# A change to a kernel

A Trainium2 kernel in raw Bass. Each change is traced through the code before it is run; then its result is given, and at the end why.

## The inputs

The reference program's inputs, by name, type and shape:

~~~text
x: float32 [6250, 64]
src: int32 [200000]
dst: int32 [200000]
edge_attr_64: float32 [200000, 64]
edge_weight: float32 [200000]
L0_gnn_weights: float32 [5]
L0_gnn_Wgcn: float32 [64, 64]
L0_gnn_bgcn: float32 [64]
L0_gnn_Wsage_s: float32 [64, 64]
L0_gnn_Wsage_n: float32 [64, 64]
L0_gnn_bsage: float32 [64]
L0_gnn_gin_eps: float32 []
L0_gnn_Wgin: float32 [64, 64]
L0_gnn_bgin: float32 [64]
L0_gnn_Wgc1: float32 [64, 64]
L0_gnn_Wgc2: float32 [64, 64]
L0_gnn_bgc: float32 [64]
L0_gnn_Wedge: float32 [64, 64]
L0_gnn_bedge: float32 [64]
~~~

## The kernel

This version passes the check below. Lines that stand in the diff are not repeated here, as marked.

~~~python
from contextlib import ExitStack
import concourse.bass as bass
import numpy as np
from concourse import mybir
F32 = mybir.dt.float32
BF16 = mybir.dt.bfloat16
I32 = mybir.dt.int32
U32 = mybir.dt.uint32
ALU = mybir.AluOpType
ACT = mybir.ActivationFunctionType
AX = mybir.AxisListType
P = 128
N, D = 6250, 64
E = 200000
TILES = 8
# ... lines 16 to 25 stand in the diff
SUMS = NPAD + WINDOW
TROW = D + 4
BLOCK = 3 * D + TROW
DEG_CHUNKS = 2
FAR = 1.0e6
EPS = 1e-5
GROUP = 7
assert CHUNKS == STEPS * UNROLL and NT % GROUP == 0 and UNROLL == 2 * DEG_CHUNKS
def build(nc, x, src, dst, edge_attr, edge_weight, mix, Wgcn, bgcn, Wsage_s, Wsage_n, bsage,
          gin_eps, Wgin, bgin, Wgc1, Wgc2, bgc, Wedge, bedge, out):
    ctx = ExitStack()
    with ctx:
        def sb(name, shape, dt=F32):
            return ctx.enter_context(nc.sbuf_tensor(name, shape, dt))
        def pb(name, shape):
            return ctx.enter_context(nc.psum_tensor(name, shape, F32))
        def sem(name):
            return ctx.enter_context(nc.semaphore(name))
        table = nc.dram_tensor("node_table", [NPAD, TROW], F32, kind="Internal").ap()
        LOW, HIGH = P, CHUNKS - P
        groups = ((0, P), (1, HIGH))
# ... lines 47 to 59 stand in the diff
        unfit_any = sb("unfit_any", [P, 1])
        fits = sb("fits", [P, 1])
        base = sb("base", [P, 2])
        base_row = sb("base_row", [1, CHUNKS], I32)
        passes = sb("passes", [1, 1], I32)
        e_src = sb("e_src", [P, CHUNKS, TILES], U32)
        e_dst = sb("e_dst", [P, CHUNKS, TILES])
        e_win = sb("e_win", [P, CHUNKS, TILES], BF16)
        e_tmp = sb("e_tmp", [P, CHUNKS, TILES])
        e_w = sb("e_w", [P, CHUNKS, TILES])
        w_parts = sb("w_parts", [P, CHUNKS, TILES, 4], BF16)
# ... lines 71 to 81 stand in the diff
        inv_root = sb("inv_root", [P, NT])
        inv_count = sb("inv_count", [P, NT])
        table_sb = sb("table_sb", [P, NT, TROW])
        idx = sb("idx", [P, UNROLL, TILES], U32)
        wroot = sb("wroot", [P, UNROLL, TILES])
        sums = sb("sums", [P, 2, SUMS])
        xT = area[0:D + 1, :]
        W_in = sb("W_in", [P, 7, D])
        b_in = sb("b_in", [D + 1, 5, D])
        mix_sb = sb("mix_sb", [P, 5])
        eps_sb = sb("eps_sb", [P, 1])
# ... lines 93 to 111 stand in the diff
        dve_chain, pass_step = sem("dve_chain"), sem("pass_step")
        pool_chain = sem("pool_chain")
# ... lines 114 to 125 stand in the diff
        wroot_ready, summed_in = sem("wroot_ready"), sem("summed_in")
        feat_ready = sem("feat_ready")
        chunk_product = sem("chunk_product")
        added = sem("added")
        weights_mixed = sem("weights_mixed")
        out_product, out_taken = sem("out_product"), sem("out_taken")
# ... lines 132 to 153 stand in the diff
            cut = full - full % 16
            v = t[0:full * NT, :].rearrange("(p t) d -> p t d", t=NT)
            rest = N - full * NT
            return ((v[0:cut], rows[0:cut]), (v[cut:full], rows[cut:full]),
                    (t[full * NT:N, :].rearrange("(p t) d -> p t d", p=1), rows[full:full + 1, 0:rest]))
# ... lines 159 to 167 stand in the diff
                sp.dma_start(to, of).then_inc(x_loaded, 16)
            sp.wait_ge(table_ready, 1)
            sp.dma_start(table.rearrange("(p t) d -> p (t d)", p=P),
                         table_sb[:, :, :].rearrange("p t d -> p (t d)")).then_inc(table_stored, 16)
            sp.wait_ge(base_stored, 1)
            n_pass = sp.value_load(passes[0:1, 0:1], min_val=1, max_val=WINDOWS)
            with sp.Fori(0, n_pass) as v:
                with sp.Fori(0, STEPS) as i:
                    for u in range(UNROLL):
                        c = i * UNROLL + u
                        start = c * CHUNK
                        if u == UNROLL - 1:
                            start = nc.s_assert_within(start - (c // (CHUNKS - 1)) * ((CHUNKS - 1) * CHUNK - LAST_START),
                                                       min_val=0, max_val=LAST_START,
                                                       skip_runtime_bounds_check_because="the last chunk is moved back")
                        sp.wait_ge(feat_ready, v * CHUNKS + c + 1)
# ... lines 184 to 210 stand in the diff
            with pool.Fori(0, n_pass) as v:
                with pool.Fori(0, STEPS) as i:
                    for u in range(UNROLL):
                        it = v * CHUNKS + i * UNROLL + u
                        pool.wait_ge(staged, it + 1)
                        pool.wait_ge(chunk_product, it + 1)
                        pool.sem_inc(gathers_begun, 1)
                        for j in range(TILES):
                            nc.gpsimd.indirect_dma_start(
                                out=feat[:, u, j, 3 * D:BLOCK], out_offset=None, in_=table,
                                in_offset=bass.IndirectOffsetOnAxis(ap=idx[:, u, j:j + 1], axis=0),
# ... lines 222 to 228 stand in the diff
                    act.dma_start(W_in[half * D:(half + 1) * D, k, :], W).then_inc(small_loaded, 16)
            for k, b in enumerate((bgcn, bsage, bgin, bgc, bedge)):
# ... lines 231 to 239 stand in the diff
                        step = v * 2 * STEPS + i * 2 + s
                        act.wait_ge(deg_product, step + 1)
                        nc.scalar.copy(w_stage[:, s], w_parts[:, bass.ds(i * UNROLL + s * DEG_CHUNKS, DEG_CHUNKS)]
                                       ).then_inc(w_staged, 1)
            act.wait_ge(root_in, 1)
            nc.scalar.activation(deg_root[:], deg_max[:, :, 0], ACT.Sqrt).then_inc(root_out, 1)
            for q in range(XFLIPS):
# ... lines 247 to 264 stand in the diff
            def link(ins):
# ... lines 266 to 287 stand in the diff
            dve.wait_ge(unfit_counted, 1)
# ... lines 289 to 315 stand in the diff
            dve.wait_ge(w_split, 1)
            n_pass = dve.value_load(passes[0:1, 0:1], min_val=1, max_val=WINDOWS)
            def window(v, count):
                nc.vector.tensor_scalar(e_tmp[:], e_dst[:], win_off[:, 0:1], -1.0, ALU.subtract, ALU.max).then_inc(pass_step, 1)
                dve.wait_ge(pass_step, count + v * 3 + 1)
                nc.vector.tensor_scalar(e_win[:], e_tmp[:], float(WINDOW), None, ALU.min).then_inc(pass_step, 1)
# ... lines 322 to 348 stand in the diff
            dve.wait_ge(deg_nodes, 1)
            nc.vector.tensor_scalar(deg_max[:], misc_ps[:, 0:2 * NT].rearrange("p (t k) -> p t k", k=2), 1.0, None,
                                    ALU.max).then_inc(root_in, 1)
            dve.wait_ge(root_in, 1)
            link(nc.vector.reciprocal(inv_count[:], deg_max[:, :, 1]))
            dve.wait_ge(root_out, 1)
            link(nc.vector.reciprocal(inv_root[:], deg_root[:]))
# ... lines 356 to 361 stand in the diff
                return nc.vector.tensor_scalar(to, of, by, None, ALU.mult)
# ... lines 363 to 375 stand in the diff
            link(plus(W_node[D:D + 1], b_in[D:D + 1, 2], mix_sb[D:D + 1, 2:3]))
            nc.vector.tensor_tensor(out=W_node[lo], in0=W_node[lo], in1=ident[lo, 0:D], op=ALU.add)
            link(plus(W_node[D:D + 1], b_in[D:D + 1, 3], mix_sb[D:D + 1, 3:4]))
            link(plus(W_node[D:D + 1], b_in[D:D + 1, 4], mix_sb[D:D + 1, 4:5]))
            dve.sem_inc(weights_mixed, 1)
            link(nc.vector.memset(win_off[:], 0.0))
# ... lines 382 to 387 stand in the diff
                        turn = v * STEPS + i + 1
                        w = e_w[:, c].unsqueeze(2).to_broadcast([P, TILES, D])
                        dve.wait_ge(chunk_product, it + 1)
                        nc.vector.tensor_tensor(
                            out=hot[:, u], in0=e_win[:, c].unsqueeze(2).to_broadcast([P, TILES, WINDOW]),
                            in1=iota_b[:, :].unsqueeze(1).to_broadcast([P, TILES, WINDOW]), op=ALU.is_equal)
                        dve.wait_ge(gathered[u], turn * (16 * TILES))
                        xs = feat[:, u, :, 3 * D:4 * D]
                        nc.vector.tensor_tensor(out=wroot[:, u], in0=e_w[:, c], in1=feat[:, u, :, 4 * D],
                                                op=ALU.mult).then_inc(wroot_ready, 1)
                        dve.wait_ge(attr_loaded[u], turn * 16)
                        nc.vector.tensor_tensor(out=attr[:, u], in0=attr[:, u], in1=xs, op=ALU.add).then_inc(summed_in, 1)
                        nc.vector.tensor_tensor(out=feat[:, u, :, 2 * D:3 * D], in0=xs, in1=w, op=ALU.mult)
                        dve.wait_ge(wroot_ready, it + 1)
                        nc.vector.tensor_tensor(out=feat[:, u, :, D:2 * D], in0=xs,
                                                in1=wroot[:, u].unsqueeze(2).to_broadcast([P, TILES, D]), op=ALU.mult)
                        dve.wait_ge(summed_in, it + 1)
                        nc.vector.scalar_tensor_tensor(out=feat[:, u, :, 0:D], in0=attr[:, u], scalar=0.0, in1=w,
                                                       op0=ALU.max, op1=ALU.mult).then_inc(feat_ready, 1)
# ... lines 407 to 414 stand in the diff
                            "p (k n) -> p k n", k=2), op=ALU.add).then_inc(added, 1)
                    for u in range(UNROLL):
                        features(u)
# ... lines 418 to 452 stand in the diff
            for g, n in groups:
                last = nc.tensor.transpose(misc_ps[0:1, P + g * P:P + g * P + n], base[0:n, g:g + 1], ident[0:n, 0:n])
            last.then_inc(base_flipped, 1)
            q = 0
            for k, rows in enumerate((row_dst, row_w, row_src)):
                if k == 1:
                    pe.wait_ge(w_loaded, ROWS_LOADED)
# ... lines 460 to 470 stand in the diff
                        last.then_inc(flipped, 1)
            pe.wait_ge(base_stored, 1)
            n_pass = pe.value_load(passes[0:1, 0:1], min_val=1, max_val=WINDOWS)
            pe.sem_inc(deg_product, 2)
            with pe.Fori(0, n_pass) as v:
                with pe.Fori(0, STEPS) as i:
                    for s in range(2):
                        step = v * 2 * STEPS + i * 2 + s
                        pe.wait_ge(hot_b_ready, step + 1)
                        pe.wait_ge(w_staged, step + 1)
                        pe.wait_ge(deg_added, step * DEG_CHUNKS + 1)
# ... lines 482 to 488 stand in the diff
                last = nc.tensor.matmul(misc_ps[:, 2 * t:2 * t + 2], deg_sum[:, t:t + (P - 1) * NT + 1:NT], part_sel[:, :],
# ... lines 490 to 502 stand in the diff
                        it = v * CHUNKS + i * UNROLL + u
                        pe.wait_ge(feat_ready, it + 1 + UNROLL)
                        pe.wait_ge(added, it + 1)
                        for k in range(2):
                            for j in range(TILES):
                                last = nc.tensor.matmul(acc_ps[u % 2][:, k * WINDOW:(k + 1) * WINDOW],
                                                        feat[:, u, j, 2 * D * k:2 * D * (k + 1)], hot[:, u, j],
# ... lines 510 to 528 stand in the diff
          "L0_gnn_Wgc1", "L0_gnn_Wgc2", "L0_gnn_bgc", "L0_gnn_Wedge", "L0_gnn_bedge")
def kernel(**inputs):
    import concourse.bacc as bacc
    from concourse.bass_utils import run_bass_kernel_spmd
    nc = bacc.Bacc("TRN2", target_bir_lowering=False, num_devices=1)
    arrays, args = {}, []
    for name in INPUTS:
        a = np.ascontiguousarray(inputs[name])
        if a.ndim == 0 or name.endswith("gin_eps"):
            a = a.reshape(1, 1)
        arrays[f"in_{name}"] = a
        args.append(nc.dram_tensor(f"in_{name}", a.shape, mybir.dt.from_np(a.dtype), kind="ExternalInput").ap())
    out = nc.dram_tensor("out", (N, D), F32, kind="ExternalOutput").ap()
    build(nc, *args, out)
    return run_bass_kernel_spmd(nc, [arrays], core_ids=[0]).results[0]["out"]
~~~

## The check

Each version is built for the chip and then run in the instruction-level simulator with its race detector on. The run must end, and the outputs must be finite and agree with the reference within bounds. A version can fail by a data race, a semaphore race, a deadlock, NaN or inf, wrong values, a read of memory that it has not written, or a refusal by the build. The simulator fills memory that was never written with NaN and refuses most reads of bytes that still belong to an earlier tile.

## Change 1, to the kernel above

~~~diff
--- before.py
+++ after.py
@@ -16,10 +16,10 @@
 CHUNK = P * TILES
 CHUNKS = -(-E // CHUNK)
 LAST_START = E - CHUNK
-LAST_NEW = E - (CHUNKS - 1) * CHUNK
+LAST_OLD = (CHUNKS - 1) * CHUNK - LAST_START
 UNROLL = 4
 STEPS = CHUNKS // UNROLL
-WINDOW = 64
+WINDOW = 48
 WINDOWS = -(-N // WINDOW)
 NT = -(-N // P)
 NPAD = P * NT
@@ -47,13 +47,14 @@
         area = sb("area", [P, NPAD])
         raw_src, raw_dst = (area[:, k * 2 * CHUNK:(k + 1) * 2 * CHUNK].bitcast(I32).rearrange("p (g e) -> p g e", g=2)
                             for k in range(2))
+        row_src = area[:, 0:2 * CHUNK].rearrange("p (g e) -> p g e", g=2)
         row_w = area[:, 4 * CHUNK:6 * CHUNK].rearrange("p (g e) -> p g e", g=2)
         attr = sb("attr", [P, UNROLL, TILES, D])
         feat = sb("feat", [P, UNROLL, TILES, BLOCK])
         attr_flat, feat_flat = (t[:, :, :, :].rearrange("p u j b -> p (u j b)") for t in (attr, feat))
-        row_src, row_real = attr_flat[:, 0:CHUNK], attr_flat[:, CHUNK:2 * CHUNK]
         hot = sb("hot", [P, UNROLL, TILES, WINDOW])
-        row_dst = hot[:, :, :, :].rearrange("p u j n -> p (u j n)").rearrange("p (g e) -> p g e", g=2)
+        row_far = hot[:, :, :, :].rearrange("p u j n -> p (u j n)")[:, 0:CHUNK]
+        row_dst = attr_flat[:, 0:2 * CHUNK].rearrange("p (g e) -> p g e", g=2)
         least = sb("least", [P, 2])
         most = sb("most", [P, 2])
         unfit = sb("unfit", [P, 2])
@@ -71,11 +72,12 @@
         ident = sb("ident", [P, P])
         ones = sb("ones", [P, P])
         iota_b = sb("iota_b", [P, WINDOW], BF16)
+        iota_t = sb("iota_t", [P, WINDOW, DEG_CHUNKS * TILES], BF16)
         win_off = sb("win_off", [P, 1])
         part_sel = sb("part_sel", [4, 2])
         part_ones = sb("part_ones", [4, 2])
         w_stage = sb("w_stage", [P, 2, DEG_CHUNKS, TILES, 4], BF16)
-        hot_b = sb("hot_b", [P, 2, DEG_CHUNKS * TILES, WINDOW], BF16)
+        hot_b = sb("hot_b", [P, 2, WINDOW, DEG_CHUNKS * TILES], BF16)
         deg_sum = feat_flat[0:4, 0:SUMS]
         deg_max = sb("deg_max", [P, NT, 2])
         deg_root = sb("deg_root", [P, NT])
@@ -93,19 +95,19 @@
         eps_ln = sb("eps_ln", [P, 1])
         gin_scale = sb("gin_scale", [P, 1])
         W_node = sb("W_node", [D + 1, D])
-        W_low = sb("W_low", [P, 2, D])
-        W_high = sb("W_high", [P, 2, D])
+        W_pair = sb("W_pair", [P, 2, 2, D])
+        h_node = sb("h_node", [P, NT, D])
         h = feat_flat[:, 0:NT * D].rearrange("p (t d) -> p t d", d=D)
-        h_tmp = feat_flat[:, NT * D:(NT + 2 * GROUP) * D].rearrange("p (k t d) -> p k t d", k=2, d=D)
-        squares = attr_flat[:, 0:GROUP * D].rearrange("p (t d) -> p t d", d=D)
+        h_tmp = feat_flat[:, NT * D:(NT + 4 * GROUP) * D].rearrange("p (k t d) -> p k t d", k=4, d=D)
+        squares = attr_flat[:, 0:2 * GROUP * D].rearrange("p (s t d) -> p s t d", s=2, d=D)
         mean = sb("mean", [P, NT])
         var = sb("var", [P, NT])
-        acc_ps = [pb(f"acc_ps{i}", [P, 512]) for i in range(2)]
-        flip_ps = [pb(f"flip_ps{i}", [P, 512]) for i in range(2)]
-        misc_ps = pb("misc_ps", [P, 512])
-        node_ps, gcn_ps, sage_ps = (pb(n, [P, 512]) for n in ("node_ps", "gcn_ps", "sage_ps"))
+        psum = pb("psum", [P, 8 * 512])
+        bank = [psum[:, k * 512:(k + 1) * 512] for k in range(8)]
+        acc_ps, flip_ps, misc_ps, node_ps = bank[0:2], bank[2:4], bank[4], bank[5:7]
+        pair_ps = psum[:, :].rearrange("p (s k t c) -> p s k t c", s=2, k=2, c=2 * D)
         dst_loaded, src_loaded, w_loaded = sem("dst_loaded"), sem("src_loaded"), sem("w_loaded")
-        pad_dst, pad_src, pad_w, pad_x = (sem(f"pad_{n}") for n in ("dst", "src", "w", "x"))
+        far_ready, pad_x, zeroed = sem("far_ready"), sem("pad_x"), sem("zeroed")
         x_loaded, small_loaded = sem("x_loaded"), sem("small_loaded")
         consts = sem("consts")
         gathers_begun, windows_set = sem("gathers_begun"), sem("windows_set")
@@ -114,12 +116,14 @@
         unfit_ready, unfit_counted = sem("unfit_ready"), sem("unfit_counted")
         base_ready, base_flipped, base_stored = sem("base_ready"), sem("base_flipped"), sem("base_stored")
         rows_ready, flipped, flip_used = sem("rows_ready"), sem("flipped"), sem("flip_used")
-        w_split = sem("w_split")
+        dst_flip_used = sem("dst_flip_used")
+        w_high, w_split = sem("w_high"), sem("w_split")
         w_staged = sem("w_staged")
         hot_b_ready, deg_product, deg_added = sem("hot_b_ready"), sem("deg_product"), sem("deg_added")
         deg_nodes, root_in, root_out = sem("deg_nodes"), sem("root_in"), sem("root_out")
         table_ready, table_stored = sem("table_ready"), sem("table_stored")
         x_flipped, x_flip_used = sem("x_flipped"), sem("x_flip_used")
+        node_product, node_taken = sem("node_product"), sem("node_taken")
         staged = sem("staged")
         gathered = [sem(f"gathered{u}") for u in range(UNROLL)]
         attr_loaded = [sem(f"attr_loaded{u}") for u in range(UNROLL)]
@@ -132,22 +136,33 @@
         centred, squared, var_ready, root_ready = sem("centred"), sem("squared"), sem("var_ready"), sem("root_ready")
         out_ready, stored = sem("out_ready"), sem("stored")
         FLIPS = 3 * 2 * (TILES // 4)
+        DST_FLIPS = FLIPS // 3
         XFLIPS = -(-NT // 4)
         GROUPS = NT // GROUP
         block = ctx.enter_context(nc.Block())
+        flat_w, flat_tmp = (t[:, :, :].rearrange("p c j -> p (c j)") for t in (e_w, e_tmp))
+        parts = w_parts[:, :, :, :].rearrange("p c j k -> p (c j) k")
+        def flip_place(t, g, n, half):
+            return t[:, g * P:g * P + n, 4 * half:4 * half + 4].rearrange("p c j -> p j c")
+        def flip_of(q, n):
+            return flip_ps[(q - 1) % 2].rearrange("p (j c) -> p j c", j=4)[:, :, 0:n]
+        def first_windows(eng, i):
+            return nc.values_load_multi_w_load_instructions(
+                base_row[0:1, bass.ds(i * UNROLL, UNROLL)], engines=(eng.engine,), min_val=0, max_val=N - 1,
+                skip_runtime_bounds_check_because="destinations are nodes")[1]
         def window_at(first, v):
             return nc.s_assert_within(first + v * WINDOW, 0, NPAD,
                                       skip_runtime_bounds_check_because="first is 0 in all passes but the first")
         def rows_of(t, c0, c1):
             return t[c0 * CHUNK:c1 * CHUNK].rearrange("(c e) -> c e", e=CHUNK)
-        FULL = CHUNKS - 1 - P
-        FULL16 = FULL - FULL % 16
         def load_rows(eng, t, rows, loaded):
             eng.dma_start(rows[:, 0, :], rows_of(t, 0, P)).then_inc(loaded, 16)
-            eng.dma_start(rows[0:FULL16, 1, :], rows_of(t, P, P + FULL16)).then_inc(loaded, 16)
-            eng.dma_start(rows[FULL16:FULL, 1, :], rows_of(t, P + FULL16, P + FULL)).then_inc(loaded, 16)
-            eng.dma_start(rows[FULL:FULL + 1, 1, CHUNK - LAST_NEW:],
-                          t[E - LAST_NEW:E].rearrange("(a e) -> a e", a=1)).then_inc(loaded, 16)
+            full = CHUNKS - 1 - P
+            cut = full - full % 16
+            eng.dma_start(rows[0:cut, 1, :], rows_of(t, P, P + cut)).then_inc(loaded, 16)
+            eng.dma_start(rows[cut:full, 1, :], rows_of(t, P + cut, P + full)).then_inc(loaded, 16)
+            eng.dma_start(rows[full:full + 1, 1, :],
+                          t[LAST_START:E].rearrange("(a e) -> a e", a=1)).then_inc(loaded, 16)
         ROWS_LOADED = 4 * 16
         def node_rows(t, rows):
             full = N // NT
@@ -159,9 +174,7 @@
         X_LOADED = 3 * 16
         @block.sync
         def _(sp):
-            sp.wait_ge(pad_dst, 1)
             load_rows(sp, dst, raw_dst, dst_loaded)
-            sp.wait_ge(pad_src, 1)
             load_rows(sp, src, raw_src, src_loaded)
             sp.wait_ge(pad_x, 1)
             for of, to in node_rows(x, table_sb[:, :, 0:D]):
@@ -184,27 +197,47 @@
                         sp.dma_start(attr[:, u, :, :].rearrange("p j d -> p (j d)"),
                                      edge_attr[bass.ds(start, CHUNK), :].rearrange(
                                          "(p j) d -> p (j d)", p=P)).then_inc(attr_loaded[u], 16)
-            sp.wait_ge(out_ready, GROUPS)
-            for to, of in node_rows(out, h):
-                sp.dma_start(to, of).then_inc(stored, 16)
-            sp.wait_ge(stored, X_LOADED)
+            full, rest = N // NT, N % NT
+            cut, n_out = full - full % 16, 0
+            of_full = out[0:full * NT, :].rearrange("(p t) d -> p t d", t=NT)
+            of_last = out[full * NT:N, :].rearrange("(p t) d -> p t d", p=1)
+            for g in range(GROUPS):
+                sp.wait_ge(out_ready, g + 1)
+                t0, t1 = g * GROUP, (g + 1) * GROUP
+                for p0, p1 in ((0, cut), (cut, full)):
+                    sp.dma_start(of_full[p0:p1, t0:t1], h[p0:p1, t0:t1]).then_inc(stored, 16)
+                    n_out += 1
+                if t0 < rest:
+                    sp.dma_start(of_last[:, t0:min(t1, rest)], h[full:full + 1, t0:min(t1, rest)]).then_inc(stored, 16)
+                    n_out += 1
+            sp.wait_ge(stored, 16 * n_out)
         @block.gpsimd
         def _(pool):
-            nc.gpsimd.memset(raw_dst[:, 1, :], int(FAR)).then_inc(pad_dst, 1)
-            nc.gpsimd.memset(raw_src[:, 1, :], 0).then_inc(pad_src, 1)
+            nc.gpsimd.memset(table_sb[:], 0.0).then_inc(pad_x, 1)
+            nc.gpsimd.memset(row_far[:], 0.0).then_inc(pool_chain, 1)
+            pool.wait_ge(pool_chain, 1)
+            nc.gpsimd.affine_select(out=row_far[:, 0:LAST_OLD], in_=row_far[:, 0:LAST_OLD], compare_op=ALU.not_equal,
+                                    fill=FAR, base=-(HIGH - 1), pattern=[[0, LAST_OLD]],
+                                    channel_multiplier=1).then_inc(far_ready, 1)
             nc.gpsimd.iota(iota_b[:], [[1, WINDOW]], base=0, channel_multiplier=0,
+                           allow_small_or_imprecise_dtypes=True).then_inc(consts, 1)
+            nc.gpsimd.iota(iota_t[:], [[1, WINDOW], [0, DEG_CHUNKS * TILES]], base=0, channel_multiplier=0,
                            allow_small_or_imprecise_dtypes=True).then_inc(consts, 1)
             nc.gpsimd.memset(ident[:], 0.0).then_inc(pool_chain, 1)
             nc.gpsimd.memset(ones[:], 1.0).then_inc(consts, 1)
-            pool.wait_ge(pool_chain, 1)
+            pool.wait_ge(pool_chain, 2)
             nc.gpsimd.affine_select(out=ident[:], in_=ident[:], compare_op=ALU.not_equal, fill=1.0, base=0,
                                     pattern=[[-1, P]], channel_multiplier=1).then_inc(consts, 1)
             nc.gpsimd.memset(part_ones[:], 1.0).then_inc(pool_chain, 1)
-            pool.wait_ge(pool_chain, 2)
+            pool.wait_ge(pool_chain, 3)
             nc.gpsimd.affine_select(out=part_sel[:, 0:1], in_=part_ones[:, 0:1], compare_op=ALU.is_ge, fill=0.0,
                                     base=2, pattern=[[0, 1]], channel_multiplier=-1).then_inc(consts, 1)
             nc.gpsimd.affine_select(out=part_sel[:, 1:2], in_=part_ones[:, 1:2], compare_op=ALU.is_ge, fill=0.0,
                                     base=-3, pattern=[[0, 1]], channel_multiplier=1).then_inc(consts, 1)
+            nc.gpsimd.memset(w_parts[:, :, :, 3:4], 1.0).then_inc(zeroed, 1)
+            nc.gpsimd.memset(deg_sum[:], 0.0).then_inc(zeroed, 1)
+            nc.gpsimd.memset(sums[:], 0.0).then_inc(zeroed, 1)
+            nc.gpsimd.memset(W_pair[:], 0.0).then_inc(zeroed, 1)
             pool.wait_ge(table_stored, 16)
             pool.wait_ge(base_stored, 1)
             n_pass = pool.value_load(passes[0:1, 0:1], min_val=1, max_val=WINDOWS)
@@ -222,7 +255,6 @@
                             ).then_inc(gathered[u], 16)
         @block.scalar
         def _(act):
-            act.wait_ge(pad_w, 1)
             load_rows(act, edge_weight, row_w, w_loaded)
             for k, W in enumerate((Wgcn, Wsage_s, Wsage_n, Wgin, Wgc1, Wgc2, Wedge)):
                 for half in range(2):
@@ -231,9 +263,25 @@
                 act.dma_start(b_in[D:D + 1, k, :], b.rearrange("(a d) -> a d", a=1)).then_inc(small_loaded, 16)
             act.dma_start(mix_sb[:, :], mix.rearrange("(a k) -> a k", a=1).to_broadcast([P, 5])).then_inc(small_loaded, 16)
             act.dma_start(eps_sb[:, :], gin_eps.to_broadcast([P, 1])).then_inc(small_loaded, 16)
+            q = DST_FLIPS
+            for to in (e_w, e_src):
+                if to is e_src:
+                    act.wait_ge(src_loaded, ROWS_LOADED)
+                    for g, n in groups:
+                        nc.scalar.copy(row_src[0:n, g], raw_src[0:n, g]).then_inc(rows_ready, 1)
+                for g, n in groups:
+                    for half in range(TILES // 4):
+                        q += 1
+                        act.wait_ge(flipped, q)
+                        nc.scalar.copy(flip_place(to, g, n, half), flip_of(q, n)).then_inc(flip_used, 1)
+                if to is e_w:
+                    act.wait_ge(flip_used, q - DST_FLIPS)
+                    nc.scalar.copy(parts[:, :, 0], flat_w).then_inc(w_high, 1)
+            act.wait_ge(flip_used, FLIPS - DST_FLIPS)
             act.wait_ge(base_stored, 1)
             n_pass = act.value_load(passes[0:1, 0:1], min_val=1, max_val=WINDOWS)
             act.wait_ge(w_split, 1)
+            act.wait_ge(zeroed, 1)
             with act.Fori(0, n_pass) as v:
                 with act.Fori(0, STEPS) as i:
                     for s in range(2):
@@ -247,18 +295,22 @@
                 n = min(4, NT - 4 * q) * P
                 act.wait_ge(x_flipped, q + 1)
                 nc.scalar.copy(xT[0:D, 4 * P * q:4 * P * q + n], flip_ps[q % 2][0:D, 0:n]).then_inc(x_flip_used, 1)
+            for g in range(GROUPS):
+                act.wait_ge(node_product, g + 1)
+                nc.scalar.copy(h_node[:, g * GROUP:(g + 1) * GROUP],
+                               node_ps[g % 2][:, 0:GROUP * D].rearrange("p (t d) -> p t d", d=D)).then_inc(node_taken, 1)
             with act.Fori(0, n_pass) as v:
                 with act.Fori(0, STEPS) as i:
                     for u in range(UNROLL):
                         act.wait_ge(feat_ready, v * CHUNKS + i * UNROLL + u + 1)
                         nc.scalar.copy(idx[:, u], e_src[:, i * UNROLL + u]).then_inc(staged, 1)
             for g in range(GROUPS):
+                tiles = slice(g * GROUP, (g + 1) * GROUP)
                 act.wait_ge(centred, g + 1)
-                if g:
-                    act.wait_ge(var_ready, g)
-                nc.scalar.activation(squares[:], h[:, g * GROUP:(g + 1) * GROUP], ACT.Square).then_inc(squared, 1)
-            act.wait_ge(var_ready, GROUPS)
-            nc.scalar.activation(deg_root[:], var[:], ACT.Sqrt, bias=eps_ln[:], scale=1.0 / D).then_inc(root_ready, 1)
+                nc.scalar.activation(squares[:, g % 2], h[:, tiles], ACT.Square).then_inc(squared, 1)
+                act.wait_ge(var_ready, g + 1)
+                nc.scalar.activation(deg_root[:, tiles], var[:, tiles], ACT.Sqrt, bias=eps_ln[:], scale=1.0 / D
+                                     ).then_inc(root_ready, 1)
         @block.vector
         def _(dve):
             chain = [0]
@@ -266,22 +318,17 @@
                 chain[0] += 1
                 ins.then_inc(dve_chain, 1)
                 dve.wait_ge(dve_chain, chain[0])
-            nc.vector.memset(row_w[:, 1, :], 0.0).then_inc(pad_w, 1)
             dve.sem_inc(deg_added, DEG_CHUNKS + 1)
             dve.sem_inc(added, 2)
             dve.sem_inc(feat_ready, UNROLL)
-            nc.vector.memset(table_sb[:], 0.0).then_inc(pad_x, 1)
-            nc.vector.memset(deg_sum[:], 0.0)
-            nc.vector.memset(sums[:], 0.0)
             nc.vector.memset(eps_ln[:], EPS)
-            link(nc.vector.memset(w_parts[:], 1.0))
+            nc.vector.memset(least[:], 0.0)
+            link(nc.vector.memset(most[:], 0.0))
             dve.wait_ge(dst_loaded, ROWS_LOADED)
-            for g in range(2):
-                link(nc.vector.tensor_copy(row_dst[:, g], raw_dst[:, g]))
-                nc.vector.tensor_reduce(out=least[:, g:g + 1], in_=row_dst[:, g], axis=AX.X, op=ALU.min)
-                link(nc.vector.scalar_tensor_tensor(out=row_real[:], in0=row_dst[:, g], scalar=float(N), in1=row_dst[:, g],
-                                                    op0=ALU.is_lt, op1=ALU.mult))
-                link(nc.vector.tensor_reduce(out=most[:, g:g + 1], in_=row_real[:], axis=AX.X, op=ALU.max))
+            for g, n in groups:
+                nc.vector.tensor_reduce(out=least[0:n, g:g + 1], in_=raw_dst[0:n, g], axis=AX.X, op=ALU.min)
+                last = nc.vector.tensor_reduce(out=most[0:n, g:g + 1], in_=raw_dst[0:n, g], axis=AX.X, op=ALU.max)
+            link(last)
             link(nc.vector.tensor_tensor(out=unfit[:], in0=most[:], in1=least[:], op=ALU.subtract))
             link(nc.vector.tensor_scalar(unfit[:], unfit[:], WINDOW - 0.5, None, ALU.is_gt))
             nc.vector.tensor_reduce(out=unfit_any[:], in_=unfit[:], axis=AX.X, op=ALU.max).then_inc(unfit_ready, 1)
@@ -289,27 +336,20 @@
             link(nc.vector.tensor_scalar(fits[:], misc_ps[:, 0:1], 0.5, None, ALU.is_lt))
             nc.vector.tensor_scalar(passes[:], fits[0:1, :], 1.0 - WINDOWS, float(WINDOWS), ALU.mult, ALU.add)
             link(nc.vector.tensor_scalar(base[:], least[:], fits[:, 0:1], None, ALU.mult))
-            for g, n in groups:
-                last = nc.vector.tensor_scalar(row_dst[0:n, g], row_dst[0:n, g], base[0:n, g:g + 1], None, ALU.subtract)
-            last.then_inc(base_ready, 1)
+            nc.vector.tensor_scalar(row_dst[:, 0], raw_dst[:, 0], base[:, 0:1], None, ALU.subtract)
+            dve.wait_ge(far_ready, 1)
+            nc.vector.scalar_tensor_tensor(out=row_dst[0:HIGH, 1], in0=raw_dst[0:HIGH, 1], scalar=base[0:HIGH, 1:2],
+                                           in1=row_far[0:HIGH], op0=ALU.subtract, op1=ALU.add).then_inc(base_ready, 1)
             dve.wait_ge(base_flipped, 1)
             nc.vector.tensor_copy(base_row[:], misc_ps[0:1, P:P + CHUNKS]).then_inc(base_stored, 1)
-            dve.wait_ge(src_loaded, ROWS_LOADED)
             q = 0
-            for k, to in enumerate((e_dst, e_w, e_src)):
-                for g, n in groups:
-                    if k == 2:
-                        nc.vector.tensor_copy(row_src[0:n], raw_src[0:n, g]).then_inc(rows_ready, 1)
-                    for half in range(TILES // 4):
-                        q += 1
-                        dve.wait_ge(flipped, q)
-                        nc.vector.tensor_copy(
-                            to[:, g * P:g * P + n, 4 * half:4 * half + 4].rearrange("p c j -> p j c"),
-                            flip_ps[(q - 1) % 2][:, :].rearrange("p (j c) -> p j c", j=4)[:, :, 0:n]).then_inc(flip_used, 1)
-            dve.wait_ge(flip_used, FLIPS)
-            flat_w, flat_tmp = (t[:, :, :].rearrange("p c j -> p (c j)") for t in (e_w, e_tmp))
-            parts = w_parts[:, :, :, :].rearrange("p c j k -> p (c j) k")
-            link(nc.vector.tensor_copy(parts[:, :, 0], flat_w))
+            for g, n in groups:
+                for half in range(TILES // 4):
+                    q += 1
+                    dve.wait_ge(flipped, q)
+                    nc.vector.tensor_copy(flip_place(e_dst, g, n, half), flip_of(q, n)).then_inc(dst_flip_used, 1)
+            dve.wait_ge(dst_flip_used, DST_FLIPS)
+            dve.wait_ge(w_high, 1)
             link(nc.vector.tensor_tensor(out=flat_tmp, in0=flat_w, in1=parts[:, :, 0], op=ALU.subtract))
             link(nc.vector.tensor_copy(parts[:, :, 1], flat_tmp))
             nc.vector.tensor_tensor(out=parts[:, :, 2], in0=flat_tmp, in1=parts[:, :, 1], op=ALU.subtract).then_inc(w_split, 1)
@@ -322,27 +362,27 @@
                 nc.vector.tensor_scalar(win_off[:], win_off[:], float(WINDOW), None, ALU.add).then_inc(pass_step, 1)
                 dve.wait_ge(pass_step, count + v * 3 + 3)
                 dve.sem_inc(windows_set, 1)
-            dve.wait_ge(consts, 5)
+            dve.wait_ge(consts, 6)
             link(nc.vector.memset(win_off[:], 0.0))
+            dve.wait_ge(zeroed, 2)
             with dve.Fori(0, n_pass) as v:
                 window(v, 0)
                 with dve.Fori(0, STEPS) as i:
+                    firsts = first_windows(dve, i)
                     for s in range(2):
                         step = v * 2 * STEPS + i * 2 + s
                         dve.wait_ge(deg_product, step + 1)
                         tiles = e_win[:, bass.ds(i * UNROLL + s * DEG_CHUNKS, DEG_CHUNKS)].rearrange("p c j -> p (c j)")
                         nc.vector.tensor_tensor(
-                            out=hot_b[:, s], in0=tiles.unsqueeze(2).to_broadcast([P, DEG_CHUNKS * TILES, WINDOW]),
-                            in1=iota_b[:, :].unsqueeze(1).to_broadcast([P, DEG_CHUNKS * TILES, WINDOW]),
-                            op=ALU.is_equal).then_inc(hot_b_ready, 1)
+                            out=hot_b[:, s], in0=tiles.unsqueeze(1).to_broadcast([P, WINDOW, DEG_CHUNKS * TILES]),
+                            in1=iota_t[:, :, :], op=ALU.is_equal).then_inc(hot_b_ready, 1)
                     for s in range(2):
                         step = v * 2 * STEPS + i * 2 + s
                         dve.wait_ge(deg_product, step + 3)
                         for k in range(DEG_CHUNKS):
-                            c = i * UNROLL + s * DEG_CHUNKS + k
-                            at = dve.value_load(base_row[0:1, bass.ds(c, 1)], min_val=0, max_val=N - 1)
-                            to = deg_sum[:, bass.ds(window_at(at, v), WINDOW)]
-                            dve.wait_ge(deg_added, v * CHUNKS + c + DEG_CHUNKS + 1)
+                            u = s * DEG_CHUNKS + k
+                            to = deg_sum[:, bass.ds(window_at(firsts[u], v), WINDOW)]
+                            dve.wait_ge(deg_added, v * CHUNKS + i * UNROLL + u + DEG_CHUNKS + 1)
                             nc.vector.tensor_tensor(out=to, in0=to, in1=acc_ps[s][0:4, k * WINDOW:(k + 1) * WINDOW],
                                                     op=ALU.add).then_inc(deg_added, 1)
             link(nc.vector.memset(xT[D:D + 1, :], 1.0))
@@ -356,6 +396,7 @@
             dve.wait_ge(x_loaded, X_LOADED)
             nc.vector.tensor_copy(table_sb[:, :, D:D + 1], inv_root[:, :].unsqueeze(2)).then_inc(table_ready, 1)
             dve.wait_ge(small_loaded, 16 * 21)
+            dve.wait_ge(zeroed, 4)
             GCN, SAGE_S, SAGE_N, GIN, GC1, GC2, EDGE = range(7)
             lo, hi = slice(0, D), slice(D, P)
             def scaled(to, of, by):
@@ -363,13 +404,13 @@
             def plus(to, of, by):
                 return nc.vector.scalar_tensor_tensor(out=to, in0=of, scalar=by, in1=to, op0=ALU.mult, op1=ALU.add)
             link(nc.vector.tensor_scalar(gin_scale[:], eps_sb[:], 1.0, mix_sb[:, 2:3], ALU.add, ALU.mult))
-            scaled(W_low[lo, 0], W_in[lo, EDGE], mix_sb[lo, 4:5])
-            scaled(W_high[hi, 0], W_in[hi, GCN], mix_sb[hi, 0:1])
-            scaled(W_high[hi, 1], W_in[hi, SAGE_N], mix_sb[hi, 1:2])
-            scaled(W_low[lo, 1], W_in[lo, GIN], mix_sb[lo, 2:3])
+            scaled(W_pair[lo, 0, 0], W_in[lo, EDGE], mix_sb[lo, 4:5])
+            scaled(W_pair[hi, 0, 1], W_in[hi, GCN], mix_sb[hi, 0:1])
+            scaled(W_pair[hi, 1, 1], W_in[hi, SAGE_N], mix_sb[hi, 1:2])
+            scaled(W_pair[lo, 1, 0], W_in[lo, GIN], mix_sb[lo, 2:3])
             nc.vector.tensor_scalar(W_node[lo], W_in[lo, SAGE_S], mix_sb[lo, 1:2], None, ALU.mult)
             link(scaled(W_node[D:D + 1], b_in[D:D + 1, 0], mix_sb[D:D + 1, 0:1]))
-            plus(W_low[lo, 1], W_in[lo, GC2], mix_sb[lo, 3:4])
+            plus(W_pair[lo, 1, 0], W_in[lo, GC2], mix_sb[lo, 3:4])
             plus(W_node[lo], W_in[lo, GIN], gin_scale[lo])
             link(plus(W_node[D:D + 1], b_in[D:D + 1, 1], mix_sb[D:D + 1, 1:2]))
             plus(W_node[lo], W_in[lo, GC1], mix_sb[lo, 3:4])
@@ -382,6 +423,7 @@
             with dve.Fori(0, n_pass) as v:
                 window(v, n_pass * 3)
                 with dve.Fori(0, STEPS) as i:
+                    firsts = first_windows(dve, i)
                     def features(u):
                         c = i * UNROLL + u
                         it = v * CHUNKS + c
@@ -407,8 +449,7 @@
                     def add(u):
                         c = i * UNROLL + u
                         it = v * CHUNKS + c
-                        at = dve.value_load(base_row[0:1, bass.ds(c, 1)], min_val=0, max_val=N - 1)
-                        to = sums[:, :, bass.ds(window_at(at, v), WINDOW)]
+                        to = sums[:, :, bass.ds(window_at(firsts[u], v), WINDOW)]
                         dve.wait_ge(chunk_product, it + 1 + UNROLL)
                         dve.wait_ge(added, it + 2)
                         nc.vector.tensor_tensor(out=to, in0=to, in1=acc_ps[u % 2][:, 0:2 * WINDOW].rearrange(
@@ -418,35 +459,32 @@
                         if u:
                             add(u - 1)
                     add(UNROLL - 1)
+            def per_node(t, tiles):
+                return t[:, tiles].unsqueeze(2).to_broadcast([P, GROUP, D])
             for g in range(GROUPS):
-                tiles = slice(g * GROUP, (g + 1) * GROUP)
-                cols = GROUP * D
-                def per_node(t):
-                    return t[:, tiles].unsqueeze(2).to_broadcast([P, GROUP, D])
-                def ps(t):
-                    return t[:, 0:cols].rearrange("p (t d) -> p t d", d=D)
+                tiles, s = slice(g * GROUP, (g + 1) * GROUP), g % 2
+                relu_gcn, wx_sage = (pair_ps[:, s, k, 0:GROUP] for k in range(2))
+                t0, t1 = h_tmp[:, 2 * s], h_tmp[:, 2 * s + 1]
                 dve.wait_ge(out_product, g + 1)
-                nc.vector.tensor_tensor(out=h_tmp[:, 0], in0=ps(gcn_ps), in1=per_node(inv_root), op=ALU.mult)
-                link(nc.vector.tensor_tensor(out=h_tmp[:, 1], in0=ps(sage_ps), in1=per_node(inv_count), op=ALU.mult))
-                link(nc.vector.tensor_tensor(out=h_tmp[:, 0], in0=h_tmp[:, 0], in1=h_tmp[:, 1], op=ALU.add))
-                nc.vector.tensor_tensor(out=h[:, tiles], in0=ps(node_ps), in1=h_tmp[:, 0], op=ALU.add).then_inc(out_taken, 1)
+                nc.vector.tensor_tensor(out=t0, in0=relu_gcn[:, :, D:2 * D], in1=per_node(inv_root, tiles), op=ALU.mult)
+                nc.vector.tensor_tensor(out=t1, in0=wx_sage[:, :, D:2 * D], in1=per_node(inv_count, tiles), op=ALU.mult)
+                link(nc.vector.tensor_tensor(out=h[:, tiles], in0=relu_gcn[:, :, 0:D], in1=h_node[:, tiles], op=ALU.add))
+                link(nc.vector.tensor_tensor(out=t0, in0=t0, in1=t1, op=ALU.add))
+                nc.vector.tensor_tensor(out=h[:, tiles], in0=wx_sage[:, :, 0:D], in1=h[:, tiles], op=ALU.add).then_inc(out_taken, 1)
                 dve.wait_ge(out_taken, g + 1)
+                link(nc.vector.tensor_tensor(out=h[:, tiles], in0=h[:, tiles], in1=t0, op=ALU.add))
                 link(nc.vector.tensor_reduce(out=mean[:, tiles], in_=h[:, tiles], axis=AX.X, op=ALU.add))
                 link(nc.vector.tensor_scalar(mean[:, tiles], mean[:, tiles], 1.0 / D, None, ALU.mult))
-                nc.vector.tensor_tensor(out=h[:, tiles], in0=h[:, tiles], in1=per_node(mean), op=ALU.subtract).then_inc(centred, 1)
+                nc.vector.tensor_tensor(out=h[:, tiles], in0=h[:, tiles], in1=per_node(mean, tiles), op=ALU.subtract).then_inc(centred, 1)
                 dve.wait_ge(squared, g + 1)
-                nc.vector.tensor_reduce(out=var[:, tiles], in_=squares[:], axis=AX.X, op=ALU.add).then_inc(var_ready, 1)
-            dve.wait_ge(root_ready, 1)
-            link(nc.vector.reciprocal(var[:], deg_root[:]))
-            for g in range(GROUPS):
-                tiles = slice(g * GROUP, (g + 1) * GROUP)
-                nc.vector.tensor_tensor(out=h[:, tiles], in0=h[:, tiles],
-                                        in1=var[:, tiles].unsqueeze(2).to_broadcast([P, GROUP, D]),
-                                        op=ALU.mult).then_inc(out_ready, 1)
+                nc.vector.tensor_reduce(out=var[:, tiles], in_=squares[:, s], axis=AX.X, op=ALU.add).then_inc(var_ready, 1)
+                dve.wait_ge(root_ready, g + 1)
+                link(nc.vector.reciprocal(var[:, tiles], deg_root[:, tiles]))
+                nc.vector.tensor_tensor(out=h[:, tiles], in0=h[:, tiles], in1=per_node(var, tiles), op=ALU.mult).then_inc(out_ready, 1)
         @block.tensor
         def _(pe):
             pe.sem_inc(chunk_product, UNROLL)
-            pe.wait_ge(consts, 5)
+            pe.wait_ge(consts, 6)
             pe.wait_ge(unfit_ready, 1)
             nc.tensor.matmul(misc_ps[:, 0:1], ones[:], unfit_any[:], start=True, stop=True).then_inc(unfit_counted, 1)
             pe.wait_ge(base_ready, 1)
@@ -460,11 +498,13 @@
                 for g, n in groups:
                     if k == 2:
                         pe.wait_ge(rows_ready, g + 1)
-                    v = (rows[:, g] if k < 2 else rows[:, :]).rearrange("c (p j) -> c j p", j=TILES)
+                    v = rows[:, g].rearrange("c (p j) -> c j p", j=TILES)
                     for half in range(TILES // 4):
                         q += 1
-                        if q > 2:
-                            pe.wait_ge(flip_used, q - 2)
+                        if 2 < q <= DST_FLIPS + 2:
+                            pe.wait_ge(dst_flip_used, q - 2)
+                        elif q > DST_FLIPS + 2:
+                            pe.wait_ge(flip_used, q - 2 - DST_FLIPS)
                         for j in range(4):
                             last = nc.tensor.transpose(flip_ps[(q - 1) % 2][:, j * P:j * P + n],
                                                        v[0:n, 4 * half + j], ident[0:n, 0:n])
@@ -482,7 +522,7 @@
                         for k in range(DEG_CHUNKS):
                             for j in range(TILES):
                                 last = nc.tensor.matmul(acc_ps[s][0:4, k * WINDOW:(k + 1) * WINDOW], w_stage[:, s, k, j],
-                                                        hot_b[:, s, k * TILES + j], start=(j == 0), stop=(j == TILES - 1))
+                                                        hot_b[:, s, :, k * TILES + j], start=(j == 0), stop=(j == TILES - 1))
                         last.then_inc(deg_product, 1)
             pe.wait_ge(deg_added, n_pass * CHUNKS + DEG_CHUNKS + 1)
             for t in range(NT):
@@ -490,13 +530,23 @@
                                         start=True, stop=True)
             last.then_inc(deg_nodes, 1)
             pe.wait_ge(x_loaded, X_LOADED)
-            pe.wait_ge(flip_used, FLIPS)
+            pe.wait_ge(flip_used, FLIPS - DST_FLIPS)
             for q in range(XFLIPS):
                 if q >= 2:
                     pe.wait_ge(x_flip_used, q - 1)
                 for t in range(4 * q, min(4 * q + 4, NT)):
                     last = nc.tensor.transpose(flip_ps[q % 2][0:D, (t % 4) * P:(t % 4 + 1) * P], table_sb[:, t, 0:D], ident[:])
                 last.then_inc(x_flipped, 1)
+            pe.wait_ge(weights_mixed, 1)
+            pe.wait_ge(x_flip_used, XFLIPS)
+            for g in range(GROUPS):
+                if g >= 2:
+                    pe.wait_ge(node_taken, g - 1)
+                for n in range(GROUP):
+                    t = g * GROUP + n
+                    last = nc.tensor.matmul(node_ps[g % 2][:, n * D:(n + 1) * D], xT[:, t * P:(t + 1) * P], W_node[:, :],
+                                            start=True, stop=True)
+                last.then_inc(node_product, 1)
             with pe.Fori(0, n_pass) as v:
                 with pe.Fori(0, STEPS) as i:
                     for u in range(UNROLL):
@@ -510,19 +560,15 @@
                                                         start=(j == 0), stop=(j == TILES - 1))
                         last.then_inc(chunk_product, 1)
             pe.wait_ge(added, n_pass * CHUNKS + 2)
-            pe.wait_ge(weights_mixed, 1)
-            pe.wait_ge(x_flip_used, XFLIPS)
+            pe.wait_ge(node_taken, GROUPS)
             for g in range(GROUPS):
-                if g:
-                    pe.wait_ge(out_taken, g)
-                for n in range(GROUP):
-                    t, to = g * GROUP + n, slice(n * D, (n + 1) * D)
-                    nodes = slice(t, t + (P - 1) * NT + 1, NT)
-                    nc.tensor.matmul(node_ps[:, to], sums[0:D, 0, nodes], W_low[0:D, 0], start=True, stop=False)
-                    nc.tensor.matmul(node_ps[:, to], sums[0:D, 1, nodes], W_low[0:D, 1], start=False, stop=False)
-                    nc.tensor.matmul(node_ps[:, to], xT[:, t * P:(t + 1) * P], W_node[:, :], start=False, stop=True)
-                    nc.tensor.matmul(gcn_ps[:, to], sums[D:P, 0, nodes], W_high[D:P, 0], start=True, stop=True)
-                    last = nc.tensor.matmul(sage_ps[:, to], sums[D:P, 1, nodes], W_high[D:P, 1], start=True, stop=True)
+                if g >= 2:
+                    pe.wait_ge(out_taken, g - 1)
+                for k in range(2):
+                    for n in range(GROUP):
+                        t = g * GROUP + n
+                        last = nc.tensor.matmul(pair_ps[:, g % 2, k, n], sums[:, k, t:t + (P - 1) * NT + 1:NT],
+                                                W_pair[:, k].rearrange("p a d -> p (a d)"), start=True, stop=True)
                 last.then_inc(out_product, 1)
 INPUTS = ("x", "src", "dst", "edge_attr_64", "edge_weight", "L0_gnn_weights", "L0_gnn_Wgcn", "L0_gnn_bgcn",
           "L0_gnn_Wsage_s", "L0_gnn_Wsage_n", "L0_gnn_bsage", "L0_gnn_gin_eps", "L0_gnn_Wgin", "L0_gnn_bgin",
~~~

### Trace

1. The hunks in order.
 - Constants: `LAST_OLD` replaces `LAST_NEW`, `WINDOW` 64 to 48.
 - Buffers: `row_src` in `area`, `row_far` in `hot`, `row_dst` in `attr`; new `iota_t`; `hot_b` transposed; `W_pair`, `h_node`, four `h_tmp` slots, two `squares` slots; one `psum` tensor cut into banks.
 - Semaphores: `far_ready`, `zeroed`, `dst_flip_used`, `w_high`, `node_product`, `node_taken`; three pads gone.
 - Helpers and `load_rows`: last chunk loaded whole.
 - SP: per-group stores. Pool: memsets, `row_far`, `iota_t`. ACT: flips of `e_w` and `e_src`, `h_node` copies, per-group roots.
 - DVE: int32 reductions, four windows per load, paired output. PE: split flip waits, node products, paired matmuls.

2. Sizes. CHUNKS = 196, STEPS = 49, HIGH = 68, NT = 49, NPAD = 6272, SUMS = 6320, LAST_START = 198976, LAST_OLD = 199680 - 198976 = 704. `row_dst` needs 2048 of `attr_flat`'s 4*8*64 = 2048. `row_far` needs 1024 of `hot`'s 1536. `h_tmp` ends at 77*64 = 4928 of 8320, `squares` at 896. All fit.

3. SBUF bytes. area 25088, attr 8192, feat 33280, hot 6144, five e_ buffers 28224, w_parts 12544, table_sb 13328, sums 50560, h_node 12544 make 189904. The rest (ident, ones, iotas, hot_b, w_stage, weights, base_row, per-node vectors) adds about 13 KB, near 203 KB. The Trainium skill's SBUF page gives about 208 KiB, 212992 bytes, so about 10 KB remain.

4. Are unloaded rows read now that the pads are gone? full = 67, cut = 64: partitions 0..63, 64..66 and 67 are loaded, four DMAs, 64 = `ROWS_LOADED`. Reductions, conversions and transposes use `[0:n]` with n = 68. `least` and `most` are zeroed first, so `unfit[:]` reads finite rows. The slices cover it.

5. Are the last chunk's 704 repeated edges counted twice? `affine_select` has value p - 67, zero only at partition 67, where FAR goes into columns 0:704. Destinations become about 1e6, are clamped to 48, and miss iota 0..47. In multi-pass mode 1e6 - 6288 still clamps. `pool_chain` 1 orders the memset, and DVE waits on `far_ready`. The edge-attribute DMA already moves that chunk back, so rows agree.

6. WINDOW 48. Wide spans set `passes` to 131; the last window starts at 6240 and ends at 6288, below 6320. Accumulator slices are 0:48 and 48:96, and the 96 columns split with k=2. Values up to 48 are exact in bf16.

7. Pool counts. `consts`: iota_b, iota_t, ones, ident, two part_sel = 6, matching both waits of 6. `pool_chain`: row_far 1, ident 2, part_ones 3, each waited. `zeroed`: w_parts 1, deg_sum 2, sums 3, W_pair 4; ACT waits 1 before staging, DVE 2 before degrees and 4 before weights. Each core takes Pool instructions in sequence, so count n does cover the first n memsets. The memset of lane 3 of `w_parts` is disjoint from lanes 0, 1 and 2.

8. Flips. DST_FLIPS = 4. PE q=3,4 wait dst 1,2; q=5,6 wait dst 3,4; q=7 waits `flip_used` 1, which frees q=5's bank; q=12 waits 6. ACT starts at q=5 with bank (q-1)%2 = 0. After q=8 it waits `flip_used` 4, then writes `w_high`, which DVE waits for. Does in-place `row_src` lose data? Input and output have equal width and the same address, element by element, and PE waits `rows_ready`. `e_src` is complete at `flip_used` 8, awaited by ACT.

9. Reuse of aliases. SP loads `attr` only after `table_ready`, which follows `deg_nodes`; PE had read `row_dst` before that. The early `feat_ready` of 4 therefore opens nothing. `xT` over `area` is written after `deg_product` counts that PE makes after all flips. `hot` is rewritten by DVE, itself the reader of `row_far`, after its wait for `base_flipped`, which PE raises behind `base_ready`.

10. Degree phase. `hot_b[p,s,w,c]` compares tile c with w; the matmul reads `[:, s, :, k*8+j]`, 48 elements with step 16, matching `w_stage[:, s, k, j]`. `firsts[u]` covers base_row i*4..i*4+3, up to 195. `deg_added` starts at 3; c=0 waits 3, c=1 waits 4, c=195 waits 198. The load follows `w_split`, later on DVE than the `base_row` copy. The loader's return layout is not printed, and nothing shown contradicts `[1]`.

11. Node products. Seven groups use banks 5 and 6; g=2 waits `node_taken` 1, g=6 waits 5. ACT copies before staging; PE waits `weights_mixed`, which DVE raises before its main loop. No cycle forms: ACT needs only PE here, and DVE's main loop needs them later.

12. Output PSUM. s=0 is banks 0..3, s=1 banks 4..7, each k two banks. Slot n starts at 128n, so n=3 ends at 512 and no matmul crosses. PE first waits `added` 198 and `node_taken` 7, closing banks 0,1 and 5,6; banks 2,3 were closed by `x_flip_used`, bank 4 by DVE's read before its later `added` increments. g=2 waits `out_taken` 1, raised by the last PSUM read of group 0. The PSUM page's bank collision is thus excluded.

13. Algebra. Rows lo of k=0 hold edge sums and hi the GCN sums; k=1 holds weighted sums and the SAGE sums. `W_pair[lo,0,0]`, `[hi,0,1]`, `[lo,1,0]`, `[hi,1,1]` put low products in 0:D and high ones in D:2D; the zero blocks kill crossing. DVE scales the high parts by inv_root and inv_count and adds both low parts and `h_node`. Each tensor_tensor has at most one PSUM input.

14. Tail order on DVE. The link after the first `h` add covers the unlinked t0 and t1; t0's sum is linked; `out_taken` orders the next read of `h`. ACT squares group g after `centred`, and DVE waits `squared` before scaling. `squares` slot 0 is rewritten at g=2 after ACT has waited `var_ready` 2. `deg_root` and `var` slices are disjoint per group.

15. Stores. 14 DMAs plus one for t0 = 0, 7, 14, 21 (rest = 27) give 18, and the wait is 288. The last piece is 21:27 against 21:27 of partition 127. Each follows its own `out_ready`; later groups write other tiles.

16. No fault was found. The riskiest access is `pair_ps` over banks still used by other engines, closed by `pe.wait_ge(node_taken, GROUPS)` together with the `added` wait. What remains uncertain is builder acceptance of the int32 operands and the multi-value load. The forecast is a pass.

Verdict before the run: it passes the check (chance of passing: 84 in 100).

### Result

The version passed the check.

## Why change 1 passed

A near version failed with a semaphore race:

~~~text
SemaphoreRace: Activation (I-379) increments semaphore 121:flip_used from 4 to 5 and is not ordered after PE (I-1217)'s wait for it >= 4, which can be met by DVE (I-631) (incremented it to 4) and also by this update: on hardware the wait may pass after either.
~~~

From that version to this one (the hunks that bear on the fault; 2 others are left out):

~~~diff
--- before.py
+++ after.py
@@ -117,4 +117,5 @@
         base_ready, base_flipped, base_stored = sem("base_ready"), sem("base_flipped"), sem("base_stored")
         rows_ready, flipped, flip_used = sem("rows_ready"), sem("flipped"), sem("flip_used")
+        dst_flip_used = sem("dst_flip_used")
         w_high, w_split = sem("w_high"), sem("w_split")
         w_staged = sem("w_staged")
@@ -136,4 +137,5 @@
         out_ready, stored = sem("out_ready"), sem("stored")
         FLIPS = 3 * 2 * (TILES // 4)
+        DST_FLIPS = FLIPS // 3
         XFLIPS = -(-NT // 4)
         GROUPS = NT // GROUP
@@ -262,5 +264,5 @@
             act.dma_start(mix_sb[:, :], mix.rearrange("(a k) -> a k", a=1).to_broadcast([P, 5])).then_inc(small_loaded, 16)
             act.dma_start(eps_sb[:, :], gin_eps.to_broadcast([P, 1])).then_inc(small_loaded, 16)
-            q = FLIPS // 3
+            q = DST_FLIPS
             for to in (e_w, e_src):
                 if to is e_src:
@@ -274,10 +276,11 @@
                         nc.scalar.copy(flip_place(to, g, n, half), flip_of(q, n)).then_inc(flip_used, 1)
                 if to is e_w:
-                    act.wait_ge(flip_used, q)
+                    act.wait_ge(flip_used, q - DST_FLIPS)
                     nc.scalar.copy(parts[:, :, 0], flat_w).then_inc(w_high, 1)
-            act.wait_ge(flip_used, FLIPS)
+            act.wait_ge(flip_used, FLIPS - DST_FLIPS)
             act.wait_ge(base_stored, 1)
             n_pass = act.value_load(passes[0:1, 0:1], min_val=1, max_val=WINDOWS)
             act.wait_ge(w_split, 1)
+            act.wait_ge(zeroed, 1)
             with act.Fori(0, n_pass) as v:
                 with act.Fori(0, STEPS) as i:
@@ -345,5 +348,6 @@
                     q += 1
                     dve.wait_ge(flipped, q)
-                    nc.vector.tensor_copy(flip_place(e_dst, g, n, half), flip_of(q, n)).then_inc(flip_used, 1)
+                    nc.vector.tensor_copy(flip_place(e_dst, g, n, half), flip_of(q, n)).then_inc(dst_flip_used, 1)
+            dve.wait_ge(dst_flip_used, DST_FLIPS)
             dve.wait_ge(w_high, 1)
             link(nc.vector.tensor_tensor(out=flat_tmp, in0=flat_w, in1=parts[:, :, 0], op=ALU.subtract))
@@ -497,6 +502,8 @@
                     for half in range(TILES // 4):
                         q += 1
-                        if q > 2:
-                            pe.wait_ge(flip_used, q - 2)
+                        if 2 < q <= DST_FLIPS + 2:
+                            pe.wait_ge(dst_flip_used, q - 2)
+                        elif q > DST_FLIPS + 2:
+                            pe.wait_ge(flip_used, q - 2 - DST_FLIPS)
                         for j in range(4):
                             last = nc.tensor.transpose(flip_ps[(q - 1) % 2][:, j * P:j * P + n],
@@ -524,5 +531,5 @@
             last.then_inc(deg_nodes, 1)
             pe.wait_ge(x_loaded, X_LOADED)
-            pe.wait_ge(flip_used, FLIPS)
+            pe.wait_ge(flip_used, FLIPS - DST_FLIPS)
             for q in range(XFLIPS):
                 if q >= 2:
~~~

The sharpest hazard is the shared `flip_ps` pair, because DVE now drains the first four flips and ACT the other eight.

In the near version both engines incremented `flip_used`. PE, before q = 6, waited for `flip_used` >= 4 to reuse the bank of q = 4, `flip_ps[1]`. DVE's copies for q = 1 to 4 supply four increments. PE could already have issued q = 5, whose own wait needs only 3, and ACT's copy of q = 5 needs only `flipped` >= 5. Nothing orders that copy after DVE's fourth. A count of 4 could therefore be three DVE copies plus one ACT copy, with DVE still reading `flip_ps[1]`. The message names this pair: DVE's increment to 4 and Activation's from 4 to 5, against PE's wait for 4.

The passing version gives each producer its own counter. DVE uses `.then_inc(dst_flip_used, 1)`. PE waits `pe.wait_ge(dst_flip_used, q - 2)` up to q = 6, then `pe.wait_ge(flip_used, q - 2 - DST_FLIPS)`, which is 1 at q = 7 and 6 at q = 12.

The rule is in the message: a wait must not be satisfiable by another engine's increment that is ordered neither after the wait nor after the increments that the wait counts. The overwrite on a chip is possible, not run.

The trace in hindsight. The forecast was right. Step 8 decided it: its counts of `dst_flip_used` 1 to 4 and `flip_used` 1 to 6 are correct. It never asked why the counters are separate or which engine could satisfy each wait, so it closed the risk by arithmetic only.

Step 5 is false in "1e6 - 6288": with 131 windows the last offset subtracted is 130*48 = 6240, and 6288 is only that window's end. The clamp to 48 still holds.

Step 10 rested on a guess about the loader's return layout. The pass settles that doubt, and step 16's doubt about the builder accepting the int32 operands and the multi-value load. It settles nothing about the chip.

To carry over. When a change splits the draining of one buffer ring between two engines, check for each wait on the shared counter whether the second engine's first increment can stand in for the first engine's last one. Separate counters with rebased wait values close that case.
